# A change to a kernel

A Trainium2 kernel in raw Bass. Each change is traced through the code before it is run; then its result is given, and at the end why.

## The inputs

From the reference program:

~~~python
kernel_name = 'mk_perceiver_d2_seqx_r8_e2c65c'
~~~

The reference program's inputs, by name, type and shape:

~~~text
x: float32 [4, 128, 128]
ctx_1024: float32 [4, 2048, 128]
L0_xattn_Wq: float32 [128, 128]
L0_xattn_bq: float32 [128]
L0_xattn_Wk: float32 [128, 128]
L0_xattn_bk: float32 [128]
L0_xattn_Wv: float32 [128, 128]
L0_xattn_bv: float32 [128]
L0_xattn_Wo: float32 [128, 128]
L0_xattn_bo: float32 [128]
L0_attn_W_in: float32 [128, 512]
L0_attn_conv_w: float32 [256, 1, 4]
L0_attn_conv_b: float32 [256]
L0_attn_W_x: float32 [256, 40]
L0_attn_W_dt: float32 [8, 256]
L0_attn_b_dt: float32 [256]
L0_attn_A_log: float32 [256, 16]
L0_attn_D: float32 [256]
L0_attn_W_out: float32 [256, 128]
L0_ffn_w_gate: float32 [512, 128]
L0_ffn_w_up: float32 [512, 128]
L0_ffn_w_down: float32 [128, 512]
L1_xattn_Wg: float32 [128, 128]
L1_xattn_bg: float32 [128]
L1_xattn_Wo: float32 [128, 128]
L1_xattn_bo: float32 [128]
L1_attn_w_qkv: float32 [384, 128]
L1_attn_w_proj: float32 [128, 128]
L1_attn_b_proj: float32 [128]
L1_attn_rel_bias_table: float32 [32, 16]
L1_ffn_W1: float32 [512, 128]
L1_ffn_b1: float32 [512]
L1_ffn_W2: float32 [128, 512]
L1_ffn_b2: float32 [128]
~~~

## The kernel

This version passes the check below. Parts that the changes do not touch are left out, as marked.

~~~python
from contextlib import ExitStack
import concourse.bass as bass
from concourse import mybir
ALU = mybir.AluOpType
ACT = mybir.ActivationFunctionType
F32 = mybir.dt.float32
BF16 = mybir.dt.bfloat16
AX = mybir.AxisListType.X
P = 128
NB = 4
D = 128
T = NB * P
NH, HD = 16, 8
HG = 4
NG = NH // HG
# ... lines 16 to 40 left out
STAGES = (dict(heads=6, sums=7, inverse=7, scale=7, project=8, add=8, rstd=10, norm=10, turn=12),
          dict(inverse=5, scale=7, add=7, rstd=9, norm=11))
COPIED_BY_ACT = (0, 2), (0, 1, 2, 3)
LESS_BY_DVE = 2
def due(ph, t, stage):
    at = t - STAGES[ph][stage]
    return at // NG if at % NG == 0 and 0 <= at // NG < NB else None
# ... lines 48 to 50 left out
FILLS = {"early_in": 22, "ctx_rest": 8, "first_scores": 3, "first_exp": 9, "last_exps": 14, "bc_parts": 16, "hidden": 12, "hidden_rest": 12, "swiglu_out": 4}
SSM_GROUPS = [(0, 2, [(1, 0), (1, 2 * P)], (0, 0)), (2, 3, [(2, 0), (2, P)], (2, 2 * P)),
              (3, 4, [(3, 0), (5, 0)], (7, 0))]
def places(fields):
    at, out = 0, {}
    for name, width in fields:
        out[name] = (at, at + width)
        at += width
    return out, at
def two_layers(nc, early, cols, late, rows, ctx_T, taps, ctx, out):
    st = ExitStack()
    with st:
# ... lines 63 to 93 left out
        rstd = sb("rstd", [P, NB])
# ... lines 95 to 111 left out
        def turn(branch, shape, dt=F32, at=None):
# ... lines 113 to 116 left out
            at = used.get(branch, 0) if at is None else at
            used[branch] = at + words
            assert used[branch] <= REGION, (branch, used[branch])
            flat = region[:, at:at + words]
# ... lines 121 to 127 left out
        wz = turn("heads", [2, HG, NG, HG, HD], at=used["ssm"])
# ... lines 129 to 141 left out
        state = turn("ssm", [3, T], at=loop_at)
        c_sb = turn("ssm", [2, T])
        read = turn("ssm", [3, T])
        skip = turn("skip", [DH, P], at=loop_at + 12 * T)
# ... lines 146 to 153 left out
        q_heads = turn("heads", [HG, T], at=8960)
        probs_T = turn("heads", [2 * NG, HG, P])
        w_names = ["w_gateT", "w_upT", "w_downT", "w1T", "w2T"]
        wq = [sb(f"wq_{n}", [P, INNER], BF16) for n in w_names]
        w_pair = sb("w_pair", [2, 1])
        w_diag = sb("w_diag", [2, 2])
        q_abs = sb("q_abs", [P, NB])
        q_step = sb("q_step", [P, NB])
        q_inv = sb("q_inv", [P, NB])
        q_mul = sb("q_mul", [P, NB])
        q_gate = sb("q_gate", [P, NB])
        q_up = sb("q_up", [P, NB])
        q_rnd = turn("swiglu", [NB, D])
        xq = sb("xq", [P, NB, D], BF16)
        xq_T = sb("xq_T", [P, T], BF16)
        sw = turn("swiglu", [NB, INNER])
        hid = turn("swiglu", [NB, INNER])
        h_abs = sb("h_abs", [P, NB])
        h_step = sb("h_step", [P, NB])
        h_inv = sb("h_inv", [P, NB])
        h_mul = sb("h_mul", [P, NB])
        h_out = sb("h_out", [P, NB])
        h_rnd = turn("swiglu", [NB, INNER])
        hq = turn("swiglu", [NB, INNER], BF16)
        hq_T = turn("swiglu", [NB, IC, P], BF16)
        neg_biased = turn("self", [4, HG, P])
        c_gate = sb("c_gate", [P, NB])
        row_max = sb("row_max", [P, NB, 4])
        top = sb("top", [P, NB])
        top_c = sb("top_c", [P, NB])
        shift = sb("shift", [P, NB])
        part_sum = sb("part_sum", [P, NB, 4])
        sums = sb("sums", [P, NB])
        inv = sb("inv", [P, NB])
        p2 = turn("gated", [2, 4, 512])
        p2_T = turn("gated", [4, 4, P])
        mix_T = turn("gated", [2, P])
        g_T = turn("gated", [T])
        rel_bias = turn("gated", [NH, P])
        ext = sb("ext", [P, 2, 2, IC])
        ext_row = sb("ext_row", [2 * IC, 2])
        ident_255 = sb("ident_255", [2 * IC, 2 * IC])
        neg_round = sb("neg_round", [P, 1])
        rng = sb("rng", [P, 2, 2])
        zs = sb("zs", [P, 2, 8])
        t1 = turn("mlp", [T])
        t2 = turn("mlp", [T])
        h_T = turn("mlp", [IC, T])
        h_r1 = turn("mlp", [IC, T])
        h_r2 = turn("mlp", [IC, T])
        h_q = turn("mlp", [IC, T], BF16)
        bank = [st.enter_context(nc.psum_tensor(f"bank{i}", [P, 512], F32)) for i in range(8)]
        def spread_bank(n):
            return 1 if n == 1 else 0
        def drives_before(k):
            return k - DH * sum(n < k // DH for n in BY_PE)
        def spreads_before(n):
            return n - sum(m < n for m in BY_PE)
        def turned_bank(w):
            return bank[(4, 7)[w % 2 == 0] if w < 4 * NB else (4, 6)[w % 2]]
# ... lines 214 to 219 stand in the diff
        def by_act(w):
            return w % NG in COPIED_BY_ACT[w // (4 * NB)]
        def copies(w):
            n = sum(by_act(i) for i in range(w))
            return {"turned_act": n, "turned_dve": w - n}
        def copied(w):
            name = "turned_act" if by_act(w) else "turned_dve"
            return S[name], copies(w + 1)[name]
        def turned_xn(n, b):
            at = bank[[4 if b % 2 else 7, 6, 5 + b % 2, 7 if b == 3 else b][n]]
            return at[:, 3 * P:4 * P] if n == 1 else at[:, b * P:b * P + P]
        def turned_xq(b):
            return bank[0 if b % 2 else 7][:, 0:P // 2].bitcast(BF16)
        names = """taps_in early_in cols_in late_in rows_in bias_out bias_in stored consts ones_set eps_set act_step dve_step
            pool_step w_red w_diag w_all w_scaled w_quant bias_vec bias_sb ln_mv ln_rstd xn xnT xnT_sb x_ready
            xb_ready q_ps q_heads wz kv_ps k_sb vT_sb v_tok_ps v_ps v_sb scores neg_max w_sums probs probs_T_ps
            turned_act turned_dve less_dve less_pool sum_ones sums_ps pv inv_sum attn proj gates_ps conv_ps w_tap u gate_sb dbc_ps
            bc_hi bc_parts dt_sb dt_ps sp_abs sp_exp dt_base delta delta_rest du du_rest read_last skip a_neg pads w_red_act b_ps c_ps c_sb
            decay drive drive_pe b_tok_ps b_tok duT duT_sb du_B state read y y2 out_ps q_mul q_rnd h_mul h_rnd xq q_gate xqT xqT_sb gate_ps up_ps silu
            hid hq hqT hqT_sb down g_ps g_sb g_scores c_gate_ps c_gate row_max shift p2 p2T p2T_sb mix mix_sb
            fin ext ext_ps ext_row rng z_inv z_out xnT_all xq8 hid_ps hid_sb h_round h_clip h_q h_q_last down8""".split()
        S = {n: sem("s_" + n) for n in names}
        ctx_T_in = [sem(f"s_ctx_T_in{b}") for b in range(NB)]
        ctx_T_rest_in = sem("s_ctx_T_rest_in")
        ctx_in = [sem(f"s_ctx_in{b}") for b in range(NB)]
        def done(ins, name):
            return ins.then_inc(S[name], 1)
        block = st.enter_context(nc.Block())
        @block.sync
        def _(sp_):
            sp_.dma_start(early_sb[:, :], early).then_inc(S["early_in"], 16)
            sp_.dma_start(ctx_T_sb[:, 0, 0:NC // 2, :], ctx_T[0][:, 0:NC // 2, :]).then_inc(ctx_T_in[0], 16)
            sp_.dma_start(cols_sb[:, :], cols).then_inc(S["cols_in"], 16)
            sp_.dma_start(ctx_T_sb[:, 0, NC // 2:NC, :], ctx_T[0][:, NC // 2:NC, :]).then_inc(ctx_T_rest_in, 16)
            for b in range(1, NB):
                sp_.dma_start(ctx_T_sb[:, b, :, :], ctx_T[b]).then_inc(ctx_T_in[b], 16)
            sp_.dma_start(rows_sb[:, :, :].rearrange("p r d -> p (r d)"),
                          rows.partition_broadcast(P)).then_inc(S["rows_in"], 16)
            sp_.dma_start(late_sb[:, :], late).then_inc(S["late_in"], 16)
            sp_.dma_start(w_tap[:, :, :].rearrange("p j c -> p (j c)"), taps.partition_broadcast(P)).then_inc(S["taps_in"], 16)
            for b in range(NB):
                sp_.dma_start(ctx_sb[:, b, :, :], ctx[b].rearrange("(p r) d -> p r d", r=NC)).then_inc(ctx_in[b], 16)
            sp_.wait_ge(S["bias_sb"], 1)
            sp_.wait_ge(S["state"], 2)
            skewed = bass.AP(bias_dram, 0, [[P * (REL + 2), NH], [REL + 2, P], [1, REL]])
            sp_.dma_start(skewed, bias_vec[:, None, 0:REL].to_broadcast([NH, P, REL])).then_inc(S["bias_out"], 16)
            sp_.wait_ge(S["bias_out"], 16)
            sp_.wait_ge(S["x_ready"], 3 * NB)
            by_query = bass.AP(bias_dram, P - 1, [[REL + 1, P], [P * (REL + 2), NH], [1, P]])
            sp_.dma_start(rel_bias[:, :, :], by_query).then_inc(S["bias_in"], 16)
            for b in (0, 2):
                sp_.wait_ge(S["x_ready"], 5 * NB + b + 1)
                sp_.dma_start(out[b], X[6][:, b, :]).then_inc(S["stored"], 16)
            sp_.wait_ge(S["stored"], 16 * NB)
        @block.gpsimd
        def _(pool):
            steps = [0]
            def link(ins):
                done(ins, "pool_step")
                steps[0] += 1
                pool.wait_ge(S["pool_step"], steps[0])
            done(pool.memset(ones[:, :], 1.0), "ones_set")
            link(pool.memset(wz[:, :, :, :, :, :].rearrange("p i j g k d -> p (i j g k d)"), 0.0))
            done(pool.memset(v_heads[:, :, :, :, :, :].rearrange("p b j g k d -> p (b j g k d)"), 0.0), "pads")
            done(pool.memset(xn_pad[:, :, 0:CONV - 1], 0.0), "pads")
            done(pool.memset(decay[:, :, 0:T:P], 0.0), "pads")
            pool.wait_ge(S["early_in"], 16)
            for i, name in enumerate(("wkT", "wvT")):
                for j in range(HG):
                    done(pool.tensor_copy(wz[:, i, j, :, j, :],
                                          E(name).rearrange("p (g k d) -> p g k d", g=NG, k=HG)[:, :, j, :]), "wz")
            def add_bias(i, name):
                pool.wait_ge(S["rows_in"], 16)
# ... lines 293 to 341 left out
        def _(act):
# ... lines 343 to 347 left out
            def rsqrt_var(i, b):
                act.wait_ge(S["ln_mv"], NB * i + b + 1)
                link(act.activation(lnv[:, b:b + 1], mv[:, b, 1:2], ACT.Ln, bias=eps_col[:, :]))
                done(act.activation(rstd[:, b:b + 1], lnv[:, b:b + 1], ACT.Exp, scale=-0.5), "ln_rstd")
# ... lines 352 to 365 left out
            def channel_inputs(i):
                b0, b1, conv_at, _ = SSM_GROUPS[i]
                n = (b1 - b0) * P
                for hf in range(DH):
                    shared = conv_at[0][0] == conv_at[1][0]
                    act.wait_ge(S["conv_ps"], DH * i + (DH if shared else hf + 1))
                    at, col = conv_at[hf]
                    done(act.activation(u[:, hf, b0 * P:b1 * P], bank[at][:, col:col + n], ACT.Silu,
                                        bias=C("conv_b", hf)), "u")
            def gates(i):
                b0, b1, _, (gate_bank, at) = SSM_GROUPS[i]
                n = (b1 - b0) * P
                act.wait_ge(S["gates_ps"], i + 1)
                done(act.activation(gate[:, :, b0 * P:b1 * P],
                                    bank[gate_bank][:, at:at + DH * n].rearrange("p (h t) -> p h t", h=DH),
                                    ACT.Silu), "gate_sb")
            def self_keys(b0, b1):
                act.wait_ge(S["kv_ps"], 2 * NB + (1 if b1 == 1 else 2 if b1 < NB else 3))
                src = bank[6 if b1 < NB else 5][:, b0 * P:b1 * P]
                done(act.activation(k_T[:, b0 * P:b1 * P], src, ACT.Copy), "k_sb")
            def copy_probs(w):
                act.wait_ge(S["probs_T_ps"], w + 1)
                if w // NG >= 2:
                    act.wait_ge(S["sums_ps"], w // NG - 1)
                done(act.activation(probs_T[:, w % (2 * NG)].rearrange("p h k -> p (h k)"), turned_bank(w)[:, :],
                                    ACT.Copy), "turned_act")
            def exponentials(w):
                own = probs[:, w % 4].rearrange("p h k -> p (h k)")
                if w >= 4 * NB:
                    act.wait_ge(S["less_pool"], w - 4 * NB + 1)
                    done(act.activation(own, own, ACT.Exp), "probs")
                elif w % NG >= LESS_BY_DVE:
                    act.wait_ge(S["less_dve"], (NG - LESS_BY_DVE) * (w // NG) + w % NG - LESS_BY_DVE + 1)
                    done(act.activation(own, own, ACT.Exp), "probs")
                else:
                    act.wait_ge(S["neg_max"], w + 1)
                    if w >= 4:
                        act.wait_ge(S["probs_T_ps"], w - 3)
                    for j in range(HG):
                        ins = act.activation(probs[:, w % 4, j, :], bank[w % NG][:, j * P:j * P + P], ACT.Exp,
                                             bias=neg_max[:, w % 4, j:j + 1])
                    done(ins, "probs")
            def sum_weights(i):
                act.wait_ge(S["late_in"], 16)
                if i:
                    act.wait_ge(S["w_red_act"], i)
                done(act.activation(w_tmp[:, :], L(w_names[i]), ACT.Abs, accum_out=w_red[:, i:i + 1]), "w_red_act")
            def inverse(v):
                act.wait_ge(S["sums_ps"], v + 1)
                if v:
                    act.wait_ge(S["attn"], v)
                link(act.activation(inv_T[:, :], sums_bank(v)[:, P:2 * P], ACT.Ln))
                done(act.activation(inv_T[:, :], inv_T[:, :], ACT.Exp, scale=-1.0), "inv_sum")
            def first_attention():
                for t in range(STEPS[0]):
                    b, g = t // NG, t % NG
                    if g == 2 and b < NB:
                        copy_probs(t - 2)
                    if b < NB:
                        exponentials(t)
                    if t == 1:
                        values(0)
                    if t == 3 or g == 1 and 0 < b < NB - 1:
                        keys(b + 1)
                        values(b + 1)
                    if g == 3 and b < NB:
# ... lines 432 to 442 stand in the diff
                    if due(0, t, "turn") is not None:
                        copy_xn_T(1, due(0, t, "turn"))
            def second_attention():
                for t in range(STEPS[1]):
                    w = 4 * NB + t
                    exponentials(w)
                    if due(1, t, "inverse") is not None:
                        inverse(NB + due(1, t, "inverse"))
                    if t % NG:
                        copy_probs(w - 1)
                    if t % NG == 3:
                        copy_probs(w)
                    if due(1, t, "rstd") is not None:
                        rsqrt_var(5, due(1, t, "rstd"))
                    if t == 4:
                        self_keys(NB - 1, NB)
            def constants():
                done(act.activation(one_hot_b[:, :], C("one_hot", 0, BC), ACT.Copy), "consts")
                done(act.activation(ident_b[:, :], ident, ACT.Copy), "consts")
                done(act.activation(ident_255[:, :], ident[0:2 * IC, 0:2 * IC], ACT.Copy, scale=INV255), "consts")
            def rates():
                a_rates = a_neg[:, :, :].rearrange("p a n -> p (a n)")
                link(act.activation(a_rates, C("a_log", 0, DH * NS), ACT.Exp))
                done(act.activation(a_rates, a_rates, ACT.Copy, scale=-1.0), "a_neg")
            act.preload_act_table_set("natural_log_exp_and_others")
            act.wait_ge(S["early_in"], 16)
            act.wait_ge(S["eps_set"], 1)
            rsqrt_var(0, 0)
            rsqrt_var(0, 1)
            copy_xn_T(0, 0)
            rsqrt_var(0, 2)
            copy_xn_T(0, 1)
            rsqrt_var(0, 3)
            act.wait_ge(S["cols_in"], 16)
            keys(0)
            copy_xn_T(0, 2)
            copy_xn_T(0, 3)
            first_attention()
            channel_inputs(0)
            channel_inputs(1)
            channel_inputs(2)
            gates(0)
            gates(1)
            act.wait_ge(S["dbc_ps"], 1)
            done(act.activation(dt_low[96:96 + DTR, :], bank[6][96:96 + DTR, :], ACT.Copy), "dt_sb")
            done(act.activation(bc_parts[:, :], bank[6][0:3 * BC, :], ACT.Copy), "bc_hi")
            gates(2)
            for hf in range(DH):
                done(act.activation(skip[:, hf, :], ident, ACT.Copy, scale=C("d_skip", hf)), "skip")
            act.preload_act_table_set("natural_log_exp_and_others")
            for hf in range(DH):
                act.wait_ge(S["dt_ps"], hf + 1)
                done(act.activation(sp[:, hf, 0, :], bank[4 + hf][:, :], ACT.Abs, bias=C("b_dt", hf)), "sp_abs")
            for hf in range(DH):
                act.wait_ge(S["sp_abs"], hf + 1)
                link(act.activation(sp[:, hf, 2, :], sp[:, hf, 0, :], ACT.Exp, scale=-1.0))
                done(act.activation(sp[:, hf, 1, :], sp[:, hf, 2, :], ACT.Ln, bias=1.0), "sp_exp")
            def copy_c(n):
                act.wait_ge(S["c_ps"], n + 1)
                if n >= 2:
                    act.wait_ge(S["read"], DH * (n - 1))
# ... lines 504 to 540 left out
            for b in range(NB):
                rsqrt_var(2, b)
# ... lines 543 to 583 left out
            rsqrt_var(3, 0)
            rsqrt_var(3, 1)
            copy_xn_T(2, 0)
            rsqrt_var(3, 2)
            copy_g(0)
            rsqrt_var(3, 3)
# ... lines 590 to 600 left out
            for b in range(NB):
# ... lines 602 to 609 left out
                if b >= 1:
                    rsqrt_var(4, b - 1)
# ... lines 612 to 615 left out
            rsqrt_var(4, NB - 1)
# ... lines 617 to 619 left out
            rsqrt_var(5, 2)
            inverse(2 * NB - 1)
            rsqrt_var(5, 3)
# ... lines 623 to 641 left out
        def _(dve):
# ... lines 643 to 658 left out
            def normed(i, b):
                dve.wait_ge(S["ln_rstd"], NB * i + b + 1)
                done(dve.tensor_scalar(xn[:, b, :], X[i][:, b, :], mv[:, b, 0:1], rstd[:, b:b + 1],
# ... lines 662 to 673 left out
            def weight_sums():
                dve.wait_ge(S["w_sums"], 1)
                link(dve.tensor_reduce(w_pair[:, :], bank[0][0:2, P:2 * P], AX, ALU.max))
                link(dve.tensor_scalar(w_scale[:, 0:3], bank[0][:, 0:3], 1.0 / (INNER * D), 1e-5, ALU.mult, ALU.max))
                done(dve.tensor_scalar(w_diag[:, :], ident[0:2, 0:2], w_pair[:, 0:1], None, ALU.mult), "w_diag")
# ... lines 679 to 684 left out
                dve.wait_ge(S["cols_in"], 16)
                cols = slice(b * P, b * P + P)
                src = bank[7][:, 0:P] if ph and b == NB - 1 else bank[5][:, cols]
                q = src[:, None, :].to_broadcast([P, HG, P])
                mask = C("head_mask", 0, HG)[:, :, None].to_broadcast([P, HG, P])
                if ph == 0:
                    ins = dve.scalar_tensor_tensor(q_heads[:, :, cols], q, C("bq"), mask, ALU.add, ALU.mult)
                else:
                    ins = dve.tensor_tensor(q_heads[:, :, cols], q, mask, ALU.mult)
                done(ins, "q_heads")
            def copy_probs(w):
                dve.wait_ge(S["probs_T_ps"], w + 1)
                if w // NG >= 2:
                    dve.wait_ge(S["sums_ps"], w // NG - 1)
                done(dve.tensor_copy(probs_T[:, w % (2 * NG)].rearrange("p h k -> p (h k)"),
                                     turned_bank(w)[:, :]), "turned_dve")
            def scaled(v):
                dve.wait_ge(S["inv_sum"], v + 1)
                dve.wait_ge(S["pv"], v + 1)
                if v >= 2:
                    dve.wait_ge(S["proj"], v - 1)
                done(dve.tensor_tensor(attn_T[:, v % 2, :], heads_bank(v)[:, 0:P], inv_T[:, :], ALU.mult), "attn")
            def maxima(w):
                dve.wait_ge(S["scores"], w // NG + 1)
                if w >= 4:
                    dve.wait_ge(S["probs"], w - 3)
                done(dve.tensor_reduce(neg_max[:, w % 4, :], bank[w % NG][:, :].rearrange("p (h k) -> p h k", h=HG),
                                       AX, ALU.max, negate=True), "neg_max")
            def less_maxima(w):
                dve.wait_ge(S["neg_max"], w + 1)
                if w >= 4:
                    dve.wait_ge(S["probs_T_ps"], w - 3)
                done(dve.tensor_tensor(probs[:, w % 4], bank[w % NG][:, :].rearrange("p (h k) -> p h k", h=HG),
                                       neg_max[:, w % 4, :, None].to_broadcast([P, HG, P]), ALU.add), "less_dve")
            def biased_maxima(w):
                t, g = w % (4 * NB), w % NG
                dve.wait_ge(S["scores"], w // NG + 1)
                dve.wait_ge(S["bias_in"], 16)
                if t >= 4:
                    dve.wait_ge(S["less_pool"], t - 3)
                for j in range(HG):
                    ins = dve.tensor_tensor_reduce(neg_biased[:, t % 4, j, :], bank[g][:, j * P:j * P + P],
                                                   rel_bias[:, HG * g + j, :], -1.0, HIGHEST,
                                                   ALU.add, ALU.min, neg_max[:, w % 4, j:j + 1])
                done(ins, "neg_max")
            def token_extremes(b):
                dve.wait_ge(S["xn"], 5 * NB + b + 1)
                dve.tensor_reduce(ext[:, 0, 0, b:b + 1], xn[:, b, :], AX, ALU.max)
                done(dve.tensor_reduce(ext[:, 0, 1, b:b + 1], xn[:, b, :], AX, ALU.min, negate=True), "ext")
            def project_add(i_out, ph, b):
                v = ph * NB + b
                dve.wait_ge(S["proj"], v + 1)
                dve.wait_ge(S["xb_ready"], 1 if ph == 0 else 3)
                done(dve.tensor_tensor(X[i_out][:, b, :], heads_bank(v)[:, 2 * P:3 * P], xb[:, b, :], ALU.add), "x_ready")
                moments(i_out, b)
            def first_attention():
                for t in range(STEPS[0]):
                    b, g = t // NG, t % NG
                    if g == 0 and b < NB:
                        for i in range(NG):
# ... lines 745 to 750 stand in the diff
                        project_add(1, 0, due(0, t, "add"))
                    if t == 1:
                        queries(0, 1)
                        dve.wait_ge(S["pads"], 1)
# ... lines 755 to 771 stand in the diff
                    w = 4 * NB + t
                    biased_maxima(w)
                    if t == 3:
                        dve.wait_ge(S["v_ps"], 1)
                        for i in range(NB):
                            done(place_values(i, bank[7][:, i * P:i * P + P]), "v_sb")
                    if t in (3, 7):
                        queries(1, (3, 7).index(t) + 2)
                    if due(1, t, "scale") is not None:
                        scaled(NB + due(1, t, "scale"))
                    if due(1, t, "norm") is not None:
                        normed(5, due(1, t, "norm"))
                        token_extremes(due(1, t, "norm"))
                    if due(1, t, "add") is not None and due(1, t, "add") < 2:
                        project_add(5, 1, due(1, t, "add"))
            def range_of_all(i):
                dve.wait_ge(S["ext_ps"], 2 * i + 1)
                done(dve.tensor_reduce(ext_row[:, i:i + 1], bank[7][0:2 * IC, 384:512], AX, ALU.max), "ext_row")
                dve.wait_ge(S["ext_ps"], 2 * i + 2)
                link(dve.tensor_reduce(rng[:, i, :], bank[7][:, 256:256 + 2 * IC].rearrange("p (m c) -> p m c", m=2),
                                       AX, ALU.max))
            def affine_step(i):
                z = zs[:, i, :]
                link(dve.tensor_scalar(z[:, 0:1], rng[:, i, 0:1], rng[:, i, 1:2], 1e-8, ALU.add, ALU.max))
                done(dve.reciprocal(z[:, 1:2], z[:, 0:1]), "z_inv")
                dve.wait_ge(S["z_inv"], i + 1)
            def affine_bounds(i, w):
                z = zs[:, i, :]
                at = mark(dve.tensor_scalar(z[:, 7:8], rng[:, i, 1:2], z[:, 1:2], 255.0, ALU.mult, ALU.mult))
                done(dve.tensor_tensor(z[:, 5:6], z[:, 0:1], w_scale[:, w:w + 1], ALU.mult), "z_out")
                after(at)
                link(dve.tensor_scalar(z[:, 2:3], z[:, 7:8], ROUND, ROUND, ALU.add, ALU.max))
                link(dve.tensor_scalar(z[:, 6:7], z[:, 2:3], ROUND + 255.0, -1.0, ALU.min, ALU.mult))
                mark(dve.tensor_scalar(z[:, 3:4], z[:, 6:7], 2.0 * ROUND, None, ALU.add))
                link(dve.tensor_scalar(z[:, 4:5], z[:, 6:7], 2.0 * ROUND, 255.0, ALU.add, ALU.add))
            done(dve.memset(eps_col[:, :], EPS), "eps_set")
            link(dve.memset(round_col[:, :], ROUND))
            link(dve.memset(neg_round[:, :], -ROUND))
            dve.wait_ge(S["early_in"], 16)
            moments(0, 0)
            moments(0, 1)
            normed(0, 0)
            moments(0, 2)
            normed(0, 1)
            moments(0, 3)
            queries(0, 0)
            normed(0, 2)
            normed(0, 3)
            first_attention()
            dve.wait_ge(S["bias_vec"], 1)
            done(dve.tensor_copy(bias_vec[:, :], bank[1][0:NH, 0:2 * P]), "bias_sb")
            dve.wait_ge(S["bc_hi"], 1)
            for rest, end in ((bank[6], 2 * BC), (bc_rest, BC)):
                link(dve.tensor_tensor(bc_rest[0:end, :], rest[0:end, :], bc_parts[0:end, :], ALU.subtract))
                done(dve.tensor_copy(bc_parts[0:end, :], bc_rest[0:end, :]), "bc_parts")
                dve.wait_ge(S["bc_parts"], 1 if end > BC else 2)
            for hf in range(DH):
                dve.wait_ge(S["sp_abs"], hf + 1)
                ins = dve.tensor_scalar(du[:, hf, :], bank[4 + hf][:, :], C("b_dt", hf), 0.0, ALU.add, ALU.max)
            done(ins, "dt_base")
            dve.wait_ge(S["dt_base"], 1)
# ... lines 833 to 877 left out
            def token_steps(src, size, step, inv, mul, pair, ready, between=()):
                cols = slice(2 * pair, 2 * pair + 2)
                between = list(between) + [None] * 3
                at = mark(dve.tensor_reduce(size[:, cols], src[:, cols, :], AX, ALU.max, apply_absolute_value=True))
                if between[0]:
                    between[0]()
                after(at)
                at = mark(dve.tensor_scalar(step[:, cols], size[:, cols], 1e-5, None, ALU.max))
                if between[1]:
                    between[1]()
                after(at)
                at = mark(dve.reciprocal(inv[:, cols], step[:, cols]))
                if between[2]:
                    between[2]()
                after(at)
# ... lines 893 to 940 left out
            def finish_gated(b):
                dve.wait_ge(S["p2"], 4 * b + 4)
                link(dve.tensor_reduce(sums[:, b:b + 1], part_sum[:, b, :], AX, ALU.add))
                link(dve.reciprocal(inv[:, b:b + 1], sums[:, b:b + 1]))
# ... lines 945 to 980 left out
            def late_normed(b):
                dve.wait_ge(S["ln_rstd"], 5 * NB + b + 1)
                done(dve.tensor_scalar(xn[:, b, :], late_proj(b), mv[:, b, 0:1], rstd[:, b:b + 1],
# ... lines 984 to 1033 left out
        def _(pe):
# ... lines 1035 to 1049 left out
            def keep_warm(n, at):
                for _ in range(n):
                    mm(bank[at][:, 0:2 * P], ones[:, :].bitcast(BF16)[:, 0:P], ones[:, :].bitcast(BF16))
            def keys_values(v, i):
# ... lines 1054 to 1057 left out
                for j in range(HG):
                    if v == i == 0 and j == HG // 2:
                        keep_warm(FILLS["ctx_rest"], 7)
# ... lines 1061 to 1070 left out
            def weight_sums():
                pe.wait_ge(S["late_in"], 16)
                pe.wait_ge(S["ones_set"], 1)
                pe.wait_ge(S["w_red"], 2)
                pe.wait_ge(S["w_red_act"], 3)
                mm(bank[0][:, 0:3], ones[:, :], w_red[:, 0:3])
                done(pe.transpose(bank[0][0:2, P:2 * P], w_red[:, 3:5], ident), "w_sums")
            def bias_by_distance():
                done(mm(bank[1][0:NH, 0:2 * P], L("bias_table")[0:NBUCKET, :], L("bias_hot")[0:NBUCKET, :]), "bias_vec")
            def spread_maxima():
                pe.wait_ge(S["w_diag"], 1)
                done(mm(bank[0][:, 8:10], ones[0:2, :], w_diag[:, :]), "w_all")
            def channels(i, part):
                b0, b1, conv_at, (gate_bank, at) = SSM_GROUPS[i]
                n = (b1 - b0) * P
                pe.wait_ge(S["xnT_sb"], NB + b1)
                if part == "gates":
                    pe.wait_ge(S["w_scaled"], 1)
                    for hf in range(DH):
                        ins = mm(bank[gate_bank][:, at + hf * n:at + hf * n + n],
                                 L("w_in")[:, (DH + hf) * P:(DH + hf + 1) * P], xn_pad[:, b0:b1, CONV - 1:])
                    done(ins, "gates_ps")
                    return
                pe.wait_ge(S["w_tap"], CONV)
                conv_bank, col = conv_at[part]
                for j in range(CONV):
                    ins = mm(bank[conv_bank][:, col:col + n], w_tap[:, j, part * P:part * P + P],
                             xn_pad[:, b0:b1, j:j + P], j == 0, j == CONV - 1)
                done(ins, "conv_ps")
            def self_queries_keys(b0, b1):
                cols = slice(b0 * P, b1 * P)
                pe.wait_ge(S["xnT_sb"], 3 * NB + b1)
                q_at, k_at = bank[5][:, cols], bank[6][:, cols]
                if b0:
                    pe.wait_ge(S["q_heads"], NB + b0)
                if b1 == NB:
                    pe.wait_ge(S["v_sb"], 2 * NB)
                    q_at, k_at = bank[7][:, 0:P], bank[5][:, cols]
                done(mm(q_at, L("wqkvT")[:, 0:D], xn_T[:, cols]), "q_ps")
                done(mm(k_at, L("wqkvT")[:, D:2 * D], xn_T[:, cols]), "kv_ps")
            def self_values():
                pe.wait_ge(S["xnT_sb"], 4 * NB)
                for b in range(NB):
                    ins = mm(bank[7][:, b * P:b * P + P], xn_T[:, b * P:b * P + P], L("wqkvT")[:, 2 * D:3 * D])
                done(ins, "v_ps")
            def turn_probs(w, fills=0):
                if w % (4 * NB) >= 2:
                    pe.wait_ge(*copied(w - 2))
                elif w == 4 * NB + 1:
                    pe.wait_ge(S["k_sb"], NB + 2)
                for _ in range(fills):
                    mm(turned_bank(w)[:, 0:2 * P], ones[:, :].bitcast(BF16)[:, 0:P], ones[:, :].bitcast(BF16))
                pe.wait_ge(S["probs"], w + 1)
                for j in range(HG):
                    ins = pe.transpose(turned_bank(w)[:, j * P:j * P + P], probs[:, w % 4, j, :], ident)
                done(ins, "probs_T_ps")
            def by_heads(v, at, left):
                for j in range(HG):
                    for g in range(NG):
                        ins = mm(at[32 * g:32 * g + 32, :], left(j, g),
                                 probs_T[:, (4 * v + g) % (2 * NG), j, :], j == 0, j == HG - 1)
                return ins
            def heads(ph, b):
                v = ph * NB + b
                for name, n in copies(4 * v + 4).items():
                    pe.wait_ge(S[name], n)
# ... lines 1137 to 1143 stand in the diff
                elif b == 1:
                    pe.wait_ge(S["q_heads"], 2 * NB)
                else:
                    pe.wait_ge(S["x_ready"], 4 * NB + b - 1)
                done(by_heads(v, heads_bank(v)[:, 0:P], lambda j, g: v_heads[:, b, j, g].rearrange("p k d -> p (k d)")), "pv")
            def head_sums(ph, b):
                v = ph * NB + b
                for name, n in copies(4 * v + 4).items():
                    pe.wait_ge(S[name], n)
                pe.wait_ge(S["sum_ones"], HG)
                done(by_heads(v, sums_bank(v)[:, P:2 * P], lambda j, g: sum_ones[:, j].rearrange("p k d -> p (k d)")),
                     "sums_ps")
            def scores(ph, b):
                cols = slice(b * P, b * P + P)
                pe.wait_ge(S["k_sb"], b + 1 if ph == 0 else NB + (1, 2, 2, 3)[b])
                pe.wait_ge(S["q_heads"], ph * NB + b + 1)
                if b and ph == 0:
                    pe.wait_ge(S["probs"], NG * (b - 1) + LESS_BY_DVE)
                    pe.wait_ge(S["less_dve"], (NG - LESS_BY_DVE) * b)
                elif b:
                    pe.wait_ge(S["neg_max"], 4 * NB + NG * b)
                for j in range(HG):
                    for g in range(NG):
                        rows = slice(32 * g, 32 * g + 32)
                        ins = mm(bank[g][:, j * P:j * P + P], q_heads[rows, j, cols], k_T[rows, cols])
                done(ins, "scores")
            def project(v, w_o):
                pe.wait_ge(S["attn"], v + 1)
                done(mm(heads_bank(v)[:, 2 * P:3 * P], attn_T[:, v % 2, :], w_o), "proj")
            def first_attention():
# ... lines 1174 to 1180 stand in the diff
                        turn_xn(0, 0, 2)
                        turn_xn(0, 0, 3)
                        pe.wait_ge(S["xnT_sb"], NB)
                        done(mm(bank[5][:, P:T], E("wqT"), xn_T[:, P:T]), "q_ps")
                        pe.wait_ge(S["wz"], 2 * HG)
# ... lines 1186 to 1210 stand in the diff
                pe.wait_ge(S["neg_max"], 8 * NB)
                mm(late_proj(b), ident, xb[:, b, :], True, False)
                pe.wait_ge(S["attn"], v + 1)
                done(mm(late_proj(b), attn_T[:, v % 2, :], L("w_projT"), False, True), "proj")
            def second_attention():
                self_queries_keys(0, 1)
                scores(1, 0)
                self_queries_keys(1, NB - 1)
                turn_xn(4, 3, NB - 1)
                self_values()
                for b in range(NB):
                    w = 4 * NB + NG * b
                    turn_probs(w, FILLS["first_exp"] if b == 0 else 0)
                    if b + 1 < NB:
                        scores(1, b + 1)
                    turn_probs(w + 1)
                    if 1 <= b < NB - 1:
                        project(NB + b - 1, L("w_projT"))
                    elif b:
                        late_project(2)
                    turn_probs(w + 2)
                    turn_probs(w + 3)
                    if b == 0:
                        self_queries_keys(NB - 1, NB)
                    if b < NB - 1:
                        heads(1, b)
                        head_sums(1, b)
                head_sums(1, NB - 1)
                heads(1, NB - 1)
                late_project(3)
            pe.wait_ge(S["ones_set"], 1)
            keep_warm(FILLS["early_in"], 7)
            pe.wait_ge(S["early_in"], 16)
            pe.wait_ge(S["wz"], HG)
            turn_xn(0, 0, 0)
            turn_xn(0, 0, 1)
            pe.wait_ge(S["xnT_sb"], 1)
            done(mm(bank[5][:, 0:P], E("wqT"), xn_T[:, 0:P]), "q_ps")
            keys_values(0, 0)
            keep_warm(FILLS["first_scores"], 7)
            first_attention()
            channels(2, 0)
            channels(2, 1)
            def small_projections(i):
                b0, b1, _, _ = SSM_GROUPS[i]
                cols = slice(b0 * P, b1 * P)
                for hf in range(DH):
                    pe.wait_ge(S["u"], DH * i + hf + 1)
                    ins = mm(bank[6][0:DBC, cols], L("w_x")[:, hf * DBC:(hf + 1) * DBC], u[:, hf, cols],
                             hf == 0, hf == DH - 1)
                return ins
            small_projections(0)
            small_projections(1)
            channels(0, "gates")
            channels(1, "gates")
            done(small_projections(2), "dbc_ps")
            channels(2, "gates")
            bias_by_distance()
            pe.wait_ge(S["dt_sb"], 1)
            for hf in range(DH):
                done(mm(bank[4 + hf][:, :], L("w_dt")[96:96 + DTR, hf * P:hf * P + P], dt_low[96:96 + DTR, :]), "dt_ps")
            keep_warm(FILLS["bc_parts"], 3)
# ... lines 1273 to 1382 left out
            keep_warm(FILLS["hidden"], 0)
# ... lines 1384 to 1387 left out
            keep_warm(FILLS["hidden_rest"], 1)
# ... lines 1389 to 1392 left out
            keep_warm(FILLS["swiglu_out"], 1)
# ... lines 1394 to 1501 left out
def packed(inputs):
    import numpy as np
    a = {k: np.asarray(v) for k, v in inputs.items()}
    def rows_of(m, at=0):
        out = np.zeros((P, m.shape[1]), np.float32)
        out[at:at + m.shape[0]] = m
# ... lines 1508 to 1556 left out
~~~

## The check

Each version is built for the chip and then run in the instruction-level simulator with its race detector on. The run must end, and the outputs must be finite and agree with the reference within bounds. A version can fail by a data race, a semaphore race, a deadlock, NaN or inf, wrong values, a read of memory that it has not written, or a refusal by the build. The simulator fills memory that was never written with NaN and refuses most reads of bytes that still belong to an earlier tile. The race detector takes semaphore waits and drains, with what follows from them, as order. Queue order serves between TensorE's matmuls and transposes, except in the row-tile case below; on another engine it does not order a compute instruction's write after an earlier compute instruction's read, whatever the distance. It also counts as data races, when nothing orders them, two engines on one PSUM bank and 32-partition quadrant, reads included; two matmuls from different row tiles of one tiling mode into one bank and quadrant; and two Pool instructions in which different Q7 cores both read or both write the same 16 partitions, the cores being counted from each operand's start partition. A wait on an engine's compute instruction covers its earlier compute instructions. Most reads of SBUF or PSUM bytes last written under another tensor's name are refused, padding included.

## Change 1, to the kernel above

~~~diff
--- before.py
+++ after.py
@@ -214,6 +214,8 @@
         def sums_bank(v):
             return bank[5] if v == 2 * NB - 1 else heads_bank(v)
         def heads_bank(v):
+            if v == NB - 1:
+                return bank[6]
             return bank[7 if v >= NB and v % 2 else 5]
         def late_proj(b):
             return bank[b - 2][:, 0:P]
@@ -432,11 +434,13 @@
                         copy_probs(t - 1)
                     if t in (2, 6, 10):
                         (constants, rates, lambda: sum_weights(0))[b]()
-                    if t in (13, 14):
-                        sum_weights(t - 12)
+                    if t in (17, 18):
+                        sum_weights(t - 16)
                     if due(0, t, "inverse") is not None:
                         inverse(due(0, t, "inverse"))
-                    if due(0, t, "rstd") is not None:
+                    if t == NG * NB - 1:
+                        rsqrt_var(1, 1)
+                    if due(0, t, "rstd") is not None and t != NG * NB - 2:
                         rsqrt_var(1, due(0, t, "rstd"))
                         if due(0, t, "rstd") == NB - 1:
                             act.preload_act_table_set("silu_and_others")
@@ -745,6 +749,8 @@
                             maxima(t + i)
                         for i in range(LESS_BY_DVE, NG):
                             less_maxima(t + i)
+                    if t == NG * NB - 1:
+                        copy_probs(t)
                     if due(0, t, "scale") is not None:
                         scaled(due(0, t, "scale"))
                     if due(0, t, "add") is not None:
@@ -755,17 +761,17 @@
                         keys_values(0)
                     if t == 3 or g == 2 and 0 < b < NB - 1:
                         keys_values(b + 1)
-                    if g in (1, 3) and b < NB:
+                    if g in (1, 3) and t < NG * NB - 1:
                         copy_probs(t)
                     if t in (2, 5):
                         queries(0, (2, 5).index(t) + 2)
-                    if t == 17:
+                    if t == 21:
                         weight_sums()
                     if due(0, t, "norm") is not None:
                         normed(1, due(0, t, "norm"))
                     if t in (11, 15):
                         reduce_weight(3 if t == 11 else 4)
-                    if t == 18:
+                    if t == 22:
                         weight_inverses()
             def second_attention():
                 for t in range(STEPS[1]):
@@ -1137,7 +1143,7 @@
                 pe.wait_ge(S["v_sb"], v + 1)
                 if ph == 0:
                     pe.wait_ge(S["q_heads"], NB)
-                    if b:
+                    if 0 < b < NB - 1:
                         pe.wait_ge(S["x_ready"], b)
                 elif b == 0:
                     pe.wait_ge(S["k_sb"], NB + 3)
@@ -1174,7 +1180,7 @@
                 for t in range(STEPS[0]):
                     b, g = t // NG, t % NG
                     if 1 <= t <= 4 * NB:
-                        turn_probs(t - 1, FILLS["last_exps"] if t == 4 * NB - 3 else 0)
+                        turn_probs(t - 1, FILLS["last_exps"] if t == NG * (NB - 1) + 1 else 0)
                     if g == 0 and b < NB:
                         scores(0, b)
                     if t == 0:
@@ -1186,25 +1192,31 @@
                         keys_values(0, 1)
                     if t == 1:
                         turn_values(0)
-                    if t == 17:
-                        weight_sums()
+                    if t == NG * NB:
+                        head_sums(0, NB - 2)
                     if due(0, t, "turn") is not None:
                         turn_xn(1, 1, due(0, t, "turn"))
                     if due(0, t, "project") is not None:
+                        if t == NG * NB:
+                            heads(0, NB - 1)
                         project(due(0, t, "project"), C("woT", 0, D))
                     if t == 2 or g == 0 and 0 < b < NB - 1:
                         keys_values(b + 1, 0)
                         keys_values(b + 1, 1)
-                    if due(0, t, "heads") is not None:
+                    if due(0, t, "heads") is not None and t < NG * NB:
                         heads(0, due(0, t, "heads"))
-                    if due(0, t, "sums") is not None:
+                    if due(0, t, "sums") is not None and t < NG * NB - 1:
                         head_sums(0, due(0, t, "sums"))
-                    if t == 19:
-                        spread_maxima()
+                    if t == 17:
+                        head_sums(0, NB - 1)
                     if t == 3 or g == 2 and 0 < b < NB - 1:
                         turn_values(b + 1)
                     for group, part in CHANNELS.get(t, ()):
                         channels(group, part)
+                    if t == 20:
+                        weight_sums()
+                    if t == 22:
+                        spread_maxima()
             def late_project(b):
                 v = NB + b
                 pe.wait_ge(S["xb_ready"], 3)
~~~

### Trace

1. The hunks, in order.
- `heads_bank(v)`: v == 3 now gives bank[6]; `sums_bank(3)` follows it.
- ACT `first_attention`: `sum_weights(1)`, `(2)` move from t = 13, 14 to 17, 18. `rsqrt_var(1, 1)` moves from t = 14 to 15, after `inverse(2)`.
- DVE: `copy_probs(15)` goes ahead of `scaled(2)` at t = 15. `weight_sums` moves from 17 to 21, `weight_inverses` from 18 to 22.
- PE `heads`: the `x_ready` wait is dropped for ph 0, b = 3.
- PE `first_attention`: the `FILLS["last_exps"]` condition is rewritten. `head_sums(0, 2)` moves from t = 15 to the top of 16. `heads(0, 3)` moves from 18 to 16, before `project(2)`. `head_sums(0, 3)` moves from 19 to 17. `weight_sums` moves from 17 to 20, `spread_maxima` from 19 to 22 (bank[0]).

2. Schedule from STAGES[0]. Project and add fall at t = 8, 12, 16, 20; inverse and scale at 7, 11, 15, 19; rstd and norm at 10, 14, 18, 22; turn at 12, 16, 20, 24. The fill condition was t == 13 and is still 4*3+1 = 13, so it is unchanged.

3. Could the late `rsqrt_var(1, 1)` deadlock? DVE at t = 14 runs `normed(1, 1)`, which waits `ln_rstd` >= 6. ACT supplies the sixth at t = 15, after `inverse(2)` waits `sums_ps` >= 3. That comes from PE `head_sums(0, 2)` at t = 16, behind `turn_probs(15)`. `turn_probs(15)` waits `copied(13)` (DVE t = 13, already passed) and `probs` >= 16. `exponentials(15)` on ACT precedes `inverse(2)`, and its `less_dve` 8 comes from DVE at t = 12. `head_sums(0, 2)` needs copies(12), all of blocks 0 to 2. Nothing in the chain needs DVE past 14, so it resolves. The order of `ln_rstd` increments on ACT stays (1,0), (1,1), (1,2).

4. DVE at t = 15. `copy_probs(15)` waits `probs_T_ps` >= 16 and `sums_ps` >= 2. PE reaches `turn_probs(15)` without `attn` 3. Afterwards `scaled(2)` needs `inv_sum` 3, `pv` 3 and `proj` 1, all available. `heads(0, 3)` waits `turned_dve` 8 and `turned_act` 8; the last ACT copy of the phase is `copy_probs(14)` at t = 15. `project(2)` comes after it and waits `attn` 3. No cycle.

5. Slots of probs_T: w = 12..15 land in slots 4..7, previously read by v = 1. `sums_ps` >= 2 covers both heads(0, 1) and head_sums(0, 1), since TensorE is in order there. Closed by the wait in `copy_probs`.

6. Dropped wait `x_ready` >= 3 for v = 3. It protected bank[5] from a write while `project_add(1, 0, 2)` reads `heads_bank(2)`. Since v = 3 now writes bank[6], that conflict does not exist. The question becomes who else uses bank[6] at this time.

7. Users of bank[6]. `turned_xn(n, b)` with n = 1 selects list entry 1, which is 6, and returns `at[:, 3 * P:4 * P]`. So every `turn_xn(1, 1, b)` writes bank[6] columns 384..511, and ACT `copy_xn_T(1, b)` reads them. The new tenant has columns 0..127 (pv), 128..255 (sums) and 256..383 (proj). The bytes are disjoint, but the bank and all four quadrants are shared. The Trainium skill's PSUM page says two engines on one bank and quadrant collide even at disjoint columns, and the check counts this.

8. PE at t = 16 in source order: `turn_probs(15)`, `head_sums(0, 2)`, `turn_xn(1, 1, 1)`, `heads(0, 3)`, `project(2)`. The transpose of block 1 lands in bank[6], then ACT at t = 16 runs `copy_xn_T(1, 1)`, which must wait for that transpose. Is `heads(0, 3)` ordered after the ACT read? Its waits are:
- `turned_act` >= 8, met by ACT t = 15, before the copy on ACT's queue;
- `turned_dve` >= 8, met by DVE t = 15;
- `v_sb` >= 4 and `q_heads` >= 4, met long before.
None of them follows `copy_xn_T(1, 1)`.

9. Could `turn_xn` itself end in a wait for `xnT_sb`? Its body is left out. Its callers write that wait separately: `turn_xn(0, 0, 3)` is followed by `pe.wait_ge(S["xnT_sb"], NB)`, and `turn_xn(0, 0, 1)` by a wait for 1. A leading wait inside it would cover only the previous block's copy. The CHANNELS matmuls, which do wait `xnT_sb` >= NB + b1, come later in the iteration than `heads(0, 3)`. So ACT reads bank[6] while 16 matmuls write all four quadrants of bank[6], with no order.

10. The same sharing at t = 20. `turn_xn(1, 1, 2)` needs `normed(1, 2)`, DVE t = 18. DVE `scaled(3)` at t = 19 reads bank[6][:, 0:P], and ACT `inverse(3)` reads bank[6][:, P:2 * P]. The visible waits between PE's `head_sums(0, 3)` and that transpose include no `attn` 4; `project(3)`, which has it, follows the transpose. After that, ACT `copy_xn_T(1, 2)` and PE `project(3)` or DVE `project_add(1, 0, 3)` meet on bank[6] too. In the old code v = 3 was in bank[5], where none of this existed.

11. The remaining moves. `weight_sums` on PE at t = 20 waits `w_red` 2 and `w_red_act` 3; ACT delivers the latter by t = 18. DVE `weight_sums` at 21 waits `w_sums` 1, `spread_maxima` at 22 waits `w_diag` 1 from DVE 21, and `weight_inverses` at 22 follows. The order is acyclic. The wait lines of `weight_inverses` and the CHANNELS table are left out. Bank[0] scores of block 3 are read by t = 12 work, whose `probs` PE has waited for.

12. Weighing. The semaphore order appears to run to the end and the arithmetic is unchanged, so neither a hang nor a read of unwritten data comes first. The bank[6] conflict between `copy_xn_T(1, 1)` on ACT and `heads(0, 3)` on PE is unordered on every schedule, and is met first; the t = 20 conflicts follow. The forecast is a data race through a PSUM bank conflict.

Verdict before the run: it fails with a data race (chance of passing: 5 in 100).

### Result

The version failed with a data race.

~~~text
PsumBankConflict: PSUM bank conflict (core 0): PE WRITE(bank6) and the earlier Activation READ(bank6) both use PSUM bank 6, partitions 0-31, and nothing orders them: the earlier instruction is Activation instruction #86 and engine PE is only synchronized with Activation instructions through #85.
Prior Instruction I-489 : ACT Activation wait:S[s_pads]>=2 out=[dt.float32@region_set+7302:[[15104, 128], [1, 128]]] in=[dt.float32@bank6_set+384:[[512, 128], [1, 128]], 0, 1, 0] func=ActivationFunctionType.Copy  update:S[s_xnT_sb]++1
Current Instruction I-2517 :  PE Matmult wait:S[s_q_heads]>=4 out=[dt.float32@bank6_set:[[512, 32], [1, 128]]] in=[dt.float32@region_set+13056:[[15104, 128], [1, 128]], dt.float32@v_heads_set+1536:[[2048, 128], [1, 32]]] start_tensor_calc=True stop_tensor_calc=False tile_size=(128, 32) tile_position=(0, 0) 
~~~

## Trying a fix

Step 8 names this race: Activation #86, reading bank6 from column 384, is `copy_xn_T(1, 1)`, and the PE Matmult waiting `s_q_heads` >= 4 is the first of `heads(0, 3)`. Block 3 needs another bank; bank[7] is free once `turned_act` reaches 8, which also cures step 10.

~~~diff
--- before.py
+++ after.py
@@ -216,5 +216,5 @@
         def heads_bank(v):
             if v == NB - 1:
-                return bank[6]
+                return bank[7]
             return bank[7 if v >= NB and v % 2 else 5]
         def late_proj(b):
~~~

Bank[7] last holds w = 14, read by ACT; `heads(0, 3)` waits `turned_act` 8 behind that read, and w = 15 uses bank[4]. The group 2 gates reach bank[7] only after `xnT_sb` 8, behind `project_add(1, 0, 3)`. The early start stays. The remaining risk is a left-out user of bank[7] or the moved weight work, which appears ordered, so a pass is likely. Chance of passing: 84 in 100.

The patched version passed the check.

The run bears out moving block 3 off `bank[6]`; it was in the simulator, not on a chip. The patch cures the race, adds no wait and keeps the early `heads(0, 3)`. It gives up only the choice of `bank[6]`. Another bank for block 3 was not the only way: moving the n = 1 slot of `turned_xn` to a free bank, or semaphore waits that order every conflicting pair, could serve too. That `bank[7]` has no further user there rested partly on left-out lines. The moved weight work was not tested alone.

## Why change 1 failed

The Trainium skill's PSUM page makes bank and 32-partition quadrant the unit of a collision, even when the columns are disjoint. Before the change, block 3 used `bank[5]` and waited for `x_ready` 3 behind the last read of block 2 there; at these steps the printed lines leave `bank[6]` to the turned blocks. That page reports `PSUM_COLLISION` and wrong read data for such an overlap, so a run on a chip could show both (not run).

The trace in hindsight. The forecast was right, for the right cause; steps 7 to 9 decided it. The counts of `ln_rstd` 6, `less_dve` 8, both copy counts 8 and the slots 4..7 hold. The result settles step 9's doubt: no wait in the unseen `turn_xn` body orders PE behind this copy. Steps 3, 9 and 11 leaned on left-out bodies or the `CHANNELS` table. The step 10 conflicts at t = 20 were not reported, as the first stopped the check; the patched version lacks them, because block 3's results use `bank[7]` while the turned blocks stay in `bank[6]`.

To carry over. When a result moves to another PSUM bank, list every other tenant of that bank at those steps, disjoint columns included, and for each pair of accesses by two engines that share a quadrant find what orders one before the other: old readers against the new TensorE writes, and the new result's readers against the old tenants' writes and reads.
